# A change to a kernel

A Trainium2 kernel in Tile for eight cores. Each change is traced through the code before it is run; then its result is given, and at the end why.

## The inputs

From the reference program:

~~~python
kernel_name = 'mk_cond_resid_d4_seqx_r2_e942bf'
~~~

The reference program's inputs, by name, type and shape, before any split over the cores:

~~~text
x: bfloat16 [32, 128, 512]
cond_1024: bfloat16 [32, 512]
L0_cond_weight: bfloat16 [512, 512]
L1_cond_Wx: bfloat16 [512, 512]
L1_cond_Wh: bfloat16 [512, 512]
L1_cond_b: bfloat16 [512]
L2_cond_base_layer: bfloat16 [512, 512]
L2_cond_w1: bfloat16 [512, 512]
L2_cond_b1: bfloat16 [512]
L2_cond_w2: bfloat16 [512, 8192]
L2_cond_b2: bfloat16 [8192]
L2_cond_ln_g: bfloat16 [512]
L2_cond_ln_b: bfloat16 [512]
L3_cond_Wx: bfloat16 [512, 2048]
L3_cond_Wh: bfloat16 [512, 2048]
L3_cond_b: bfloat16 [2048]
~~~

## The kernel

This version passes the check below.

~~~python
from contextlib import ExitStack
import concourse.bass as bass
import concourse.tile as tile
from concourse import mybir
BF = mybir.dt.bfloat16
F32 = mybir.dt.float32
ALU = mybir.AluOpType
ACT = mybir.ActivationFunctionType
PSUM = bass.MemoryType.PSUM
DRAM = bass.MemoryType.DRAM
ORDERED = {mybir.EngineType.PE, mybir.EngineType.Activation, mybir.EngineType.DVE,
           mybir.EngineType.Pool}
NB = 8
T = 128
GROUPS = [list(range(8))]
BLOCKS = [4] * 6 + [8] * 13
OUTB = [16] * 7 + [8, 4, 2, 1, 1]
L0B = [4, 12] + [16] * 7
SMALL = 6
SPLIT = [1, 2, 1]
BANKS = ["fo|i|g", "fio|g", "fo|i|g"]
ORDER = ("0I1 0I2 0I6 0I4 0I7 0I5 0o0 0i0 2g0 0g0 2f0 2i0 0f0 1i0 2o0 0g2 2f2 1f2 0f2 2i2 0i2 1i2 0o2 2g2 0f1 0i1 0I0 "
         "2f1 1f1 0g1 1f0 2g1 1i1 2i1 1g0 0o1 1g1 1g2 2o1 2o2 1o0 0I3 1o2 1o1").split()
GATE = {"i": 0, "f": 1, "o": 2, "g": 3}
J0 = [sum(SPLIT[:i]) for i in range(len(SPLIT) + 1)]
def place(group, gate):
    return BANKS[group].replace("|", "").index(gate)
def input_shard_spec():
    return {
        "x": (("core_b", "hbm"), None, None),
        "L2_cond_w2": (None, ("core_b", "hbm")),
        "L2_cond_b2": (("core_b", "hbm"),),
    }
def kchunks(h):
    return h.rearrange("(k p) n -> p k n", p=128)
def kernel(tc, ins, outs):
    nc = tc.nc
    out = outs[0]
    x, cond = ins["x"], ins["cond_1024"]
    pid = nc.partition_id()
    es = ExitStack()
    with es:
        const = es.enter_context(tc.tile_pool(name="const", bufs=1))
        dram = es.enter_context(tc.tile_pool(name="dram", bufs=1, space=DRAM))
        recv = []
        for i, n in enumerate(BLOCKS):
            if i < SMALL:
                recv.append(const.tile([128, 8, 40 * n], BF, name=f"recv{i}"))
            else:
                recv.append(dram.tile([8, 128, 40 * n], BF, name=f"recv{i}"))
        land = [dram.tile([8, 128, 4 * n * NB], BF, name=f"land{i}") if n == 16 else
                const.tile([128, 8, 4 * n * NB], BF, name=f"land{i}") for i, n in enumerate(OUTB)]
        fac = const.tile([128, 8, 128], BF, name="fac")
        ident = const.tile([128, 128], BF, name="ident")
        nc.gpsimd.memset(ident[:], 1.0)
        nc.gpsimd.affine_select(out=ident[:], in_=ident[:], pattern=[[-1, 128]], compare_op=ALU.is_equal,
                                fill=0.0, base=0, channel_multiplier=1)
        hello = const.tile([8, 64], BF, name="hello")
        hellos = const.tile([8, 8, 64], BF, name="hellos")
        nc.gpsimd.memset(hello[:], 0.0)
        eps5 = const.tile([32, 1], F32, name="eps5")
        nc.vector.memset(eps5[:], 1e-5)
        ctx = dict(tc=tc, nc=nc, ins=ins, out=out, x=x, cond=cond, pid=pid, recv=recv, land=land, fac=fac,
                   ident=ident, eps5=eps5)
        with tc.collective(replica_groups=GROUPS, sems=2 + len(BLOCKS) + len(OUTB),
                           shared_outs=[t[:] for t in recv + land + [fac, hellos]]) as cc:
            ctx["cc"] = cc
            ctx["sem_fac"] = cc.sems[0]
            ctx["sem_blk"] = cc.sems[1:1 + len(BLOCKS)]
            ctx["sem_out"] = cc.sems[1 + len(BLOCKS):-1]
            def greet():
                cc.remote_dma_broadcast_einops(hellos[:], hello[:], remote_sem=cc.sems[-1], repeat="R p f -> S p R f")
            ctx["greet"] = greet
            with tc.If(pid >= 4) as cmp:
                recurrent(**ctx)
            with cmp.Else():
                front(**ctx)
            cc.wait_inc(cc.sems[-1], 16, acquire=[hellos[:]])
def load_vecs(nc, pool, ins, eng, names):
    n = sum(c for _, c in names)
    vec = pool.tile([n, 128], BF, name="vec")
    o = 0
    for nm, c in names:
        eng.dma_start(out=vec[o:o + c, :], in_=ins[nm].rearrange("(c p) -> c p", p=128))
        o += c
    return vec
def front(tc, nc, ins, out, x, cond, pid, recv, land, fac, ident, eps5, cc, sem_fac, sem_blk, sem_out, greet):
    es = ExitStack()
    with es:
        const = es.enter_context(tc.tile_pool(name="fconst", bufs=1))
        wk = es.enter_context(tc.tile_pool(name="fwk", bufs=2))
        ps1 = es.enter_context(tc.tile_pool(name="fps1", bufs=2, space=PSUM))
        psb = es.enter_context(tc.tile_pool(name="fpsb", bufs=5, space=PSUM))
        es.enter_context(tc.manual_schedule(engines=ORDERED))
        greet()
        cown = const.tile([NB, 512], BF, name="cown")
        nc.sync.dma_start(out=cown[:], in_=cond[bass.ds((pid % 4) * NB, NB), :])
        xa = const.tile([16, NB, 512], BF, name="xa")
        nc.sync.dma_start(out=xa[:], in_=x[:, 0:16, :].rearrange("b t f -> t b f"))
        def ldw(name, src, eng):
            t = const.tile([128, 4, 512], BF, name=name)
            eng.dma_start(out=t[:], in_=kchunks(ins[src]))
            return t
        W0 = ldw("W0", "L0_cond_weight", nc.sync)
        vec = load_vecs(nc, const, ins, nc.sync, (("L1_cond_b", 4), ("L3_cond_b", 16)))
        Wx1 = ldw("Wx1", "L1_cond_Wx", nc.sync)
        Wh1 = ldw("Wh1", "L1_cond_Wh", nc.sync)
        base = ldw("base", "L2_cond_base_layer", nc.sync)
        Wx3 = const.tile([128, 4, 2048], BF, name="Wx3")
        wv = kchunks(ins["L3_cond_Wx"])
        for y in "fiog":
            cs = slice(GATE[y] * 512, GATE[y] * 512 + 512)
            nc.sync.dma_start(out=Wx3[:, :, cs], in_=wv[:, :, cs])
        xb = const.tile([112, NB, 512], BF, name="xb")
        for h in range(2):
            nc.sync.dma_start(out=xb[:, 4 * h:4 * h + 4, :], in_=x[4 * h:4 * h + 4, 16:128, :].rearrange("b t f -> t b f"))
        snd = [const.tile([128, 8, 640], BF, name=f"snd{i}") for i in range(2)]
        eps8 = const.tile([128, 1], F32, name="eps8")
        nc.vector.memset(eps8[:], 1e-8)
        warm = const.tile([128, 1], F32, name="warm")
        nc.scalar.activation(warm[:], eps8[:], ACT.Sqrt)
        mask = const.tile([128, 2 * NB], F32, name="mask")
        nc.gpsimd.memset(mask[:], 1.0)
        nc.gpsimd.affine_select(out=mask[:], in_=mask[:], pattern=[[-8, 2 * NB]], compare_op=ALU.is_ge,
                                fill=0.0, base=0, channel_multiplier=1)
        nc.gpsimd.affine_select(out=mask[:], in_=mask[:], pattern=[[8, 2 * NB]], compare_op=ALU.is_ge,
                                fill=0.0, base=7, channel_multiplier=-1)
        pc = psb.tile([128, 512], F32, name="pc", tag="pb")
        pcb = pc[:].bitcast(BF)
        for c in range(4):
            nc.tensor.transpose(pcb[:, c * NB:(c + 1) * NB], cown[:, c * 128:(c + 1) * 128], ident[:NB, :NB])
        condT = const.tile([128, 4, NB], BF, name="condT")
        nc.vector.tensor_copy(out=condT[:], in_=pcb[:, 0:4 * NB].rearrange("p (c b) -> p c b", c=4))
        ysT = const.tile([128, 4, NB], F32, name="ysT")
        nc.vector.tensor_scalar(out=ysT[:], in0=condT[:], scalar1=float(512 ** -0.5), scalar2=None, op0=ALU.mult)
        ys2 = const.tile([128, 4, NB], BF, name="ys2")
        nc.vector.tensor_mul(out=ys2[:], in0=ysT[:], in1=ysT[:])
        xT = const.tile([128, 4, T, NB], BF, name="xT")
        x1T = const.tile([128, 4, T, NB], BF, name="x1T")
        h1T = const.tile([128, 4, T, NB], BF, name="h1T")
        def xpose_first():
            for h in range(2):
                p = psb.tile([128, 512], F32, name="px", tag="pb")
                pb = p[:].bitcast(BF)
                for b in range(4):
                    for c in range(4):
                        nc.tensor.transpose(pb[:, (b * 4 + c) * 16:(b * 4 + c) * 16 + 16], xa[:, 4 * h + b, c * 128:(c + 1) * 128], ident[:16, :16])
                (nc.scalar.copy if h else nc.vector.tensor_copy)(
                    out=xT[:, :, 0:16, 4 * h:4 * h + 4], in_=pb[:, 0:256].rearrange("p (b c t) -> p c t b", b=4, c=4))
        def xpose_rest(b):
            p = psb.tile([128, 512], F32, name="px", tag="pb")
            pb = p[:].bitcast(BF)
            for c in range(4):
                nc.tensor.transpose(pb[:, c * 112:(c + 1) * 112], xb[:, b, c * 128:(c + 1) * 128], ident[:112, :112])
            (nc.scalar.copy if b % 2 else nc.vector.tensor_copy)(
                out=xT[:, :, 16:128, b], in_=pb[:, 0:448].rearrange("p (c t) -> p c t", c=4))
        xpose_first()
        def bc_t(ap3, n):
            return ap3.unsqueeze(2).to_broadcast([128, 4, n, NB])
        fl = lambda a: a.rearrange("p t b -> p (t b)")
        l1ps = {}
        dT = const.tile([128, 4, NB], F32, name="dT")
        l0_starts = [sum(L0B[:i]) for i in range(len(L0B))]
        def l0_units(blk):
            t0, n = l0_starts[blk], L0B[blk]
            N = n * NB
            cell = {}
            def scale():
                xs = wk.tile([128, 4, 16, NB], BF, name="xs")
                cell["xs"] = xs
                nc.vector.tensor_tensor(out=xs[:, :, 0:n, :], in0=xT[:, :, t0:t0 + n, :], in1=bc_t(ysT[:], n), op=ALU.mult)
            def mm(o):
                if o == 0:
                    cell["ps"] = psb.tile([128, 512], F32, name="p0", tag="pb")
                for k in range(4):
                    nc.tensor.matmul(cell["ps"][:, o * N:(o + 1) * N], lhsT=W0[:, k, o * 128:(o + 1) * 128],
                                     rhs=fl(cell["xs"][:, k, 0:n, :]), start=(o == 0 and k == 0), stop=True, skip_group_check=True)
            def fin():
                tm = wk.tile([128, 4, 16, NB], F32, name="tm0")
                nc.vector.tensor_tensor(out=tm[:, :, 0:n, :], in0=cell["ps"][:, 0:4 * N].rearrange("p (c t b) -> p c t b", c=4, b=NB),
                                        in1=bc_t(dT[:], n), op=ALU.mult)
                nc.vector.tensor_tensor(out=x1T[:, :, t0:t0 + n, :], in0=tm[:, :, 0:n, :], in1=xT[:, :, t0:t0 + n, :], op=ALU.add)
            def l1b():
                p = ps1.tile([128, 4, 16, NB], F32, name="l1p")
                for t in range(t0, t0 + n):
                    l1ps[t] = (p, t - t0)
                cell["p"] = p
                nc.tensor.matmul(p[:, :, 0:n, :].rearrange("p c t b -> p c (t b)"), lhsT=ident[:],
                                 rhs=b1b[:].unsqueeze(2).to_broadcast([128, 4, N]), start=True, stop=True, skip_group_check=True)
            def l1m(o):
                for k in range(4):
                    nc.tensor.matmul(fl(cell["p"][:, o, 0:n, :]), lhsT=Wx1[:, k, o * 128:(o + 1) * 128], rhs=fl(x1T[:, k, t0:t0 + n, :]),
                                     start=False, stop=True, skip_group_check=True)
            u = [scale] + [lambda o=o: mm(o) for o in range(4)]
            f = [fin, l1b] + [lambda o=o: l1m(o) for o in range(4)]
            return u, f
        def l1_step(t):
            p, tt = l1ps[t]
            for o in range(4):
                for k in range(4):
                    rhs = condT[:, k, :] if t == 0 else h1T[:, k, t - 1, :]
                    nc.tensor.matmul(p[:, o, tt, :], lhsT=Wh1[:, k, o * 128:(o + 1) * 128], rhs=rhs,
                                     start=False, stop=True, skip_group_check=True)
            nc.scalar.activation(h1T[:, :, t, :], p[:, :, tt, :], ACT.Tanh)
        Aall = const.tile([128, 4, 128], BF, name="Aall")
        BT = const.tile([128, 2, 128], BF, name="BT")
        def factors():
            for h in range(2):
                nc.vector.tensor_copy(out=Aall[:, :, 64 * h:64 * h + 64], in_=fac[:, 4:6, :].rearrange("p l (c f) -> p (l c) f", c=2))
            pA = psb.tile([128, 512], F32, name="pA", tag="pb")
            pAb = pA[:].bitcast(BF)
            for l in range(2):
                nc.tensor.transpose(pAb[:, l * 128:(l + 1) * 128], fac[:, 6 + l, :], ident[:])
            nc.vector.tensor_copy(out=BT[:], in_=pAb[:, 0:256].rearrange("p (c j) -> p c j", c=2))
        def l2_units(bi, t0, n):
            cell = {}
            N = n * NB
            sb = snd[bi % 2][:].rearrange("p s f -> p (s f)")[:, 0:8 * 40 * n].rearrange("p (s f) -> p s f", s=8)
            xwv = sb[:, 4:8, 0:32 * n].rearrange("p l (g f) -> p g l f", g=16)
            x3v = sb[:, 4:8, 32 * n:40 * n].rearrange("p l (c f) -> p c l f", c=4)
            def wait():
                if bi >= 2:
                    cc.wait_inc(sem_blk[bi - 2], 8, acquire=[recv[bi - 2][:]])
            def add():
                x2 = wk.tile([128, 4, 128], BF, name="x2")
                cell["x2"] = x2
                for c in range(4):
                    v = lambda a: a[:, c, t0:t0 + n, :].rearrange("p t (l b) -> p l t b", b=2)
                    nc.vector.tensor_tensor(out=x2[:, c, 0:N].rearrange("p (l t b) -> p l t b", l=4, b=2), in0=v(x1T), in1=v(h1T), op=ALU.add)
            def low():
                if bi == 0:
                    cc.wait_inc(sem_fac, 8, acquire=[fac[:]])
                    factors()
                p = psb.tile([128, 512], F32, name="pl", tag="pb")
                for k in range(4):
                    nc.tensor.matmul(p[:, 0:N], lhsT=Aall[:, k, :], rhs=cell["x2"][:, k, 0:N], start=(k == 0), stop=(k == 3))
                lm = wk.tile([128, 2, 128], BF, name="lm")
                v = lambda a: a.rearrange("p (l t b) -> p l t b", l=4, b=2)
                for h in range(2):
                    m = mask[:, h * NB:(h + 1) * NB].rearrange("p (l b) -> p l b", b=2).unsqueeze(2).to_broadcast([128, 4, n, 2])
                    nc.vector.tensor_tensor(out=v(lm[:, h, 0:N]), in0=v(p[:, 0:N]), in1=m, op=ALU.mult)
                cell["lm"] = lm
            def mm(o):
                if o == 0:
                    cell["p2"] = psb.tile([128, 512], F32, name="p2", tag="pb")
                p2 = cell["p2"]
                for k in range(4):
                    nc.tensor.matmul(p2[:, o * N:(o + 1) * N], lhsT=base[:, k, o * 128:(o + 1) * 128], rhs=cell["x2"][:, k, 0:N],
                                     start=(o == 0 and k == 0), stop=True, skip_group_check=True)
            def lowmm():
                p2 = cell["p2"]
                for o in range(4):
                    nc.tensor.matmul(p2[:, o * N:(o + 1) * N], lhsT=BT[:, o // 2, :], rhs=cell["lm"][:, o % 2, 0:N],
                                     start=False, stop=True, skip_group_check=True)
                for c in range(4):
                    nc.vector.scalar_tensor_tensor(out=x3v[:, c], in0=cell["x2"][:, c, 0:N].rearrange("p (l f) -> p l f", l=4), scalar=2.0,
                                                   in1=p2[:, c * N:(c + 1) * N].rearrange("p (l f) -> p l f", l=4), op0=ALU.mult, op1=ALU.add)
            def l3(gate, o):
                G = GATE[gate]
                if o == 0:
                    cell["p3"] = psb.tile([128, 512], F32, name="p3", tag="pb")
                    nc.tensor.matmul(cell["p3"][:, 0:4 * N].rearrange("p (j f) -> p j f", j=4), lhsT=ident[:],
                                     rhs=b3b[:, G * 4:G * 4 + 4].unsqueeze(2).to_broadcast([128, 4, N]),
                                     start=True, stop=True, skip_group_check=True)
                p3 = cell["p3"]
                for k in range(4):
                    nc.tensor.matmul(p3[:, o * N:(o + 1) * N].rearrange("p (l f) -> p l f", l=4),
                                     lhsT=Wx3[:, k, G * 512 + o * 128:G * 512 + (o + 1) * 128],
                                     rhs=x3v[:, k], start=False, stop=True, skip_group_check=True)
                if o == 3:
                    for gi in range(len(SPLIT)):
                        g = 4 * J0[gi] + place(gi, gate) * SPLIT[gi]
                        (nc.scalar.copy if bi < 6 and gate in "ig" else nc.vector.tensor_copy)(
                            out=xwv[:, g:g + SPLIT[gi]],
                            in_=p3[:, J0[gi] * N:J0[gi + 1] * N].rearrange("p (j l f) -> p j l f", l=4, j=SPLIT[gi]))
            def send():
                pat = "R p (S f) -> S p R f" if bi < SMALL else "R p (S f) -> S R p f"
                cc.remote_dma_broadcast_einops(recv[bi][:], sb.rearrange("p s f -> p (s f)"), remote_sem=sem_blk[bi], rearrange=pat)
            u = [wait, add] + [lambda o=o: mm(o) for o in range(4)]
            u = u + [low, lowmm] if bi < 4 else u[:4] + [low] + u[4:] + [lowmm]
            u += [lambda g=g, o=o: l3(g, o) for g in "fiog" for o in range(4)] + [send]
            return u
        u, f = l0_units(0)
        W0q = const.tile([128, 4, 512], BF, name="W0q")
        u[0]()
        nc.vector.tensor_mul(out=W0q[:, 0], in0=W0[:, 0], in1=W0[:, 0])
        nc.gpsimd.tensor_mul(out=W0q[:, 1], in0=W0[:, 1], in1=W0[:, 1])
        nc.scalar.activation(W0q[:, 2], W0[:, 2], ACT.Square)
        nc.vector.tensor_mul(out=W0q[:, 3], in0=W0[:, 3], in1=W0[:, 3])
        for g in u[1:]:
            g()
        for s_ in snd:
            nc.gpsimd.memset(s_[:, 0:4, :], 0.0)
        pd = psb.tile([128, 512], F32, name="pd", tag="pb")
        for i, k in enumerate((0, 2, 3, 1)):
            for o in range(4):
                nc.tensor.matmul(pd[:, o * NB:(o + 1) * NB], lhsT=W0q[:, k, o * 128:(o + 1) * 128], rhs=ys2[:, k, :],
                                 start=(o == 0 and i == 0), stop=True, skip_group_check=True)
        pt = psb.tile([128, 512], F32, name="pt", tag="pb")
        ptb = pt[:].bitcast(BF)
        nc.tensor.transpose(ptb[:, 0:20], vec[:], ident[:20, :20])
        vT = const.tile([128, 20], F32, name="vT")
        nc.vector.tensor_copy(out=vT[:], in_=ptb[:, 0:20])
        b1b = const.tile([128, 4], BF, name="b1b")
        nc.vector.tensor_copy(out=b1b[:], in_=vT[:, 0:4])
        b3b = const.tile([128, 16], BF, name="b3b")
        nc.vector.tensor_copy(out=b3b[:], in_=vT[:, 4:20])
        dsq = const.tile([128, 4 * NB], F32, name="dsq")
        nc.scalar.activation(dsq[:], pd[:, 0:4 * NB], ACT.Sqrt, bias=eps8[:])
        nc.scalar.activation(warm[:], eps8[:], ACT.Tanh)
        nc.vector.reciprocal(out=dT[:].rearrange("p c b -> p (c b)"), in_=dsq[:])
        for g in f:
            g()
        u1, f1 = l0_units(1)
        starts = [sum(BLOCKS[:i]) for i in range(len(BLOCKS))]
        plan = {}
        def put(lo, hi, units):
            for i, un in enumerate(units):
                plan.setdefault(lo + i * (hi - lo) // len(units), []).append(un)
        S = lambda t: [lambda: l1_step(t)]
        xp = [lambda b=b: xpose_rest(b) for b in range(NB)]
        u2, f2 = l0_units(2)
        L = [l2_units(bi, starts[bi], BLOCKS[bi]) for bi in range(4)]
        head = S(0) + u1[:2] + S(1) + u1[2:4] + S(2) + u1[4:] + f1[:1] + S(3) + f1[1:]
        head += L[0][:6] + S(4) + L[0][6:7] + S(5) + L[0][7:8] + S(6) + L[0][8:] + S(7)
        head += L[1][:6] + S(8) + L[1][6:7] + S(9) + L[1][7:8] + S(10) + L[1][8:]
        for i in range(4):
            head += S(11 + i) + xp[2 * i:2 * i + 2]
        head += L[2][:6] + u2[:1] + L[2][6:7] + S(15) + L[2][7:8] + u2[1:2] + L[2][8:]
        head += L[3][:6] + u2[2:3] + L[3][6:7] + u2[3:5] + f2[:1] + L[3][7:8] + L[3][8:] + f2[1:]
        for blk in range(3, len(L0B)):
            u, f = l0_units(blk)
            t0 = l0_starts[blk]
            put(t0 - 13, t0 - 8, u)
            put(t0 - 8, t0 - 7, f[:1])
            put(t0 - 6, t0 - 1, f[1:])
        for bi in range(4, len(BLOCKS)):
            us = l2_units(bi, starts[bi], BLOCKS[bi])
            s = starts[bi] + BLOCKS[bi]
            put(s, s + (4 if bi < 6 else 5 if bi < 8 else 7), us)
        for un in head:
            un()
        for t in range(16, T + 64):
            if t < T:
                l1_step(t)
            for un in plan.get(t, []):
                un()
        for bi in range(len(BLOCKS) - 2, len(BLOCKS)):
            cc.wait_inc(sem_blk[bi], 8, acquire=[recv[bi][:]])
        ot = 0
        for i, n in enumerate(OUTB):
            cc.wait_inc(sem_out[i], 8, acquire=[land[i][:]])
            if n == 16:
                lt = wk.tile([128, 4, 512], BF, name="lt")
                nc.sync.dma_start(out=lt[:], in_=land[i][4:8].rearrange("l p f -> p l f"))
                lt = lt[:]
            else:
                lt = land[i][:, 4:8, :]
            cat = wk.tile([128, 4, 16, 32], BF, name="cat")
            lv = lt.rearrange("p l (c t u b) -> p c l t u b", c=4, u=4, b=2)
            cv = cat[:, :, 0:n, :].rearrange("p c t (u l b) -> p c l t u b", u=4, b=2)
            for c in range(4):
                if n == 1:
                    nc.vector.tensor_copy(out=cat[:, c, 0, :].rearrange("p (u l b) -> p u l b", u=4, b=2),
                                          in_=lv[:, c, :, 0].rearrange("p l u b -> p u l b"))
                else:
                    for l in range(4):
                        (nc.gpsimd if l % 2 and n > 4 else nc.vector).tensor_copy(out=cv[:, c, l], in_=lv[:, c, l])
            for t0 in range(0, n, 4):
                nt = min(4, n - t0)
                N = nt * 32
                rows = wk.tile([128, 512], BF, name="rows")
                for h in range(2):
                    p = psb.tile([128, 512], F32, name="po", tag="pb")
                    pb = p[:].bitcast(BF)
                    for c in range(2):
                        nc.tensor.transpose(pb[:N, c * 128:(c + 1) * 128], cat[:, 2 * h + c, t0:t0 + nt, :].rearrange("p t b -> p (t b)"), ident[:])
                    (nc.scalar.copy if h else nc.vector.tensor_copy)(out=rows[:N, 256 * h:256 * h + 256], in_=pb[:N, 0:256])
                nc.sync.dma_start(out=out[:, ot + t0:ot + t0 + nt, :].rearrange("b t f -> t b f"), in_=rows[:N])
            ot += n
def recurrent(tc, nc, ins, out, x, cond, pid, recv, land, fac, ident, eps5, cc, sem_fac, sem_blk, sem_out, greet):
    es = ExitStack()
    with es:
        const = es.enter_context(tc.tile_pool(name="rconst", bufs=1))
        wk = es.enter_context(tc.tile_pool(name="rwk", bufs=2))
        xin = es.enter_context(tc.tile_pool(name="rxin", bufs=3))
        spool = ExitStack()
        psb = spool.enter_context(tc.tile_pool(name="rpsb", bufs=2, space=PSUM))
        es.enter_context(tc.manual_schedule(engines=ORDERED))
        greet()
        condr = const.tile([32, 512], BF, name="condr")
        nc.sync.dma_start(out=condr[:], in_=cond[:, :])
        w1 = const.tile([128, 4, 512], BF, name="w1")
        w1v = kchunks(ins["L2_cond_w1"])
        for k in range(4):
            nc.sync.dma_start(out=w1[:, k, :], in_=w1v[:, k, :])
        vec = load_vecs(nc, const, ins, nc.scalar, (("L2_cond_ln_g", 4), ("L2_cond_ln_b", 4), ("L2_cond_b1", 4)))
        b2 = const.tile([1, 2048], BF, name="b2")
        nc.sync.dma_start(out=b2[:], in_=ins["L2_cond_b2"].rearrange("(o n) -> o n", o=1))
        w2 = const.tile([128, 4, 2048], BF, name="w2")
        w2v = kchunks(ins["L2_cond_w2"])
        for k in range(3):
            nc.sync.dma_start(out=w2[:, k, :], in_=w2v[:, k, :])
        for c in range(2):
            nc.sync.dma_start(out=w2[:, 3, 1024 * c:1024 * c + 1024], in_=w2v[:, 3, 1024 * c:1024 * c + 1024])
        cown = const.tile([NB, 512], BF, name="cown")
        for u in range(4):
            nc.sync.dma_start(out=cown[2 * u:2 * u + 2, :], in_=cond[bass.ds((pid % 4) * 2 + 8 * u, 2), :])
        warm = const.tile([32, 1], F32, name="warm")
        nc.scalar.activation(warm[:], eps5[:], ACT.Sqrt)
        ones = const.tile([1, 32], BF, name="ones")
        nc.vector.memset(ones[:], 1.0)
        xm = const.tile([128, 8, 2, NB, 8], BF, name="xm")
        nc.gpsimd.memset(xm[:, 4:8], 0.0)
        st = const.tile([32, 6], F32, name="bst")
        nc.vector.bn_stats(out=st[:], in_=condr[:])
        mv = const.tile([32, 2], F32, name="mv")
        nc.vector.bn_aggr(out=mv[:], in_=st[:])
        r0 = const.tile([32, 1], F32, name="rstd0")
        nc.scalar.activation(r0[:], mv[:, 1:2], ACT.Sqrt, bias=eps5[:])
        nc.scalar.activation(warm[:], eps5[:], ACT.Gelu)
        rstd = const.tile([32, 1], F32, name="rstd")
        nc.vector.reciprocal(out=rstd[:], in_=r0[:])
        ae = const.tile([32, 512], BF, name="ae")
        nc.vector.tensor_scalar(out=ae[:], in0=condr[:], scalar1=mv[:, 0:1], scalar2=rstd[:, 0:1],
                                op0=ALU.subtract, op1=ALU.mult)
        scr = [psb.tile([128, 512], F32, name="scr", tag="pb")]
        sb0 = scr[0][:].bitcast(BF)
        nc.tensor.transpose(sb0[:, 0:12], vec[:], ident[:12, :12])
        for c in range(4):
            nc.tensor.transpose(sb0[:, 32 + c * 32:64 + c * 32], ae[:, c * 128:(c + 1) * 128], ident[:32, :32])
        vT = const.tile([128, 12], F32, name="vT")
        nc.vector.tensor_copy(out=vT[:], in_=sb0[:, 0:12])
        aeT = const.tile([128, 4, 32], BF, name="aeT")
        for c in range(4):
            nc.vector.tensor_scalar(out=aeT[:, c, :], in0=sb0[:, 32 + c * 32:64 + c * 32], scalar1=vT[:, c:c + 1],
                                    scalar2=vT[:, 4 + c:5 + c], op0=ALU.mult, op1=ALU.add)
        ph = psb.tile([128, 512], F32, name="scr", tag="pb")
        for o in range(4):
            for k in range(4):
                nc.tensor.matmul(ph[:, o * 32:(o + 1) * 32], lhsT=w1[:, k, o * 128:(o + 1) * 128], rhs=aeT[:, k, :],
                                 start=(o == 0 and k == 0), stop=True, skip_group_check=True)
        hT = const.tile([128, 4, 32], BF, name="hT")
        for o in range(4):
            nc.scalar.activation(hT[:, o, :], ph[:, o * 32:(o + 1) * 32], ACT.Gelu, bias=vT[:, 8 + o:9 + o])
        nc.scalar.activation(warm[:], eps5[:], ACT.Sigmoid)
        pw = [psb.tile([128, 8, 4, NB], F32, name=f"pw{c}") for c in range(2)]
        w2p = w2[:].rearrange("p k (c j r) -> p k c r j", c=2, r=8)
        b2p = b2[:].rearrange("o (c j r) -> o c r j", c=2, r=8)
        for k in range(-1, 4):
            for c in range(2):
                for r in range(8):
                    if k < 0:
                        nc.tensor.matmul(pw[c][:, r], lhsT=b2p[:, c, r, :], rhs=ones[:], start=(r == 0), stop=True, skip_group_check=True)
                    else:
                        nc.tensor.matmul(pw[c][:, r], lhsT=w2p[:, k, c, r, :], rhs=hT[:, k, :],
                                         start=False, stop=True, skip_group_check=True)
        for c in range(2):
            nc.vector.tensor_copy(out=xm[:, 0:4, c].rearrange("p s b r -> p r s b"), in_=pw[c][:])
        cc.remote_dma_broadcast_einops(fac[:], xm[:].rearrange("p s c b r -> p (s c b r)"), remote_sem=sem_fac,
                                       rearrange="R p (S f) -> S p R f")
        Wh = const.tile([128, 4, 2048], BF, name="Wh")
        wv = kchunks(ins["L3_cond_Wh"])
        nc.gpsimd.memset(Wh[0:1, :, 0:1], 0.0)
        for k in range(4):
            nc.sync.dma_start(out=Wh[:, k, :], in_=wv[:, k, :])
        pc = psb.tile([128, 512], F32, name="scr", tag="pb")
        pcb = pc[:].bitcast(BF)
        for c in range(4):
            nc.tensor.transpose(pcb[:, c * NB:(c + 1) * NB], cown[:, c * 128:(c + 1) * 128], ident[:NB, :NB])
        condT = const.tile([128, 4, NB], BF, name="condT")
        nc.vector.tensor_copy(out=condT[:], in_=pcb[:, 0:4 * NB].rearrange("p (c b) -> p c b", c=4))
        spool.close()
        psg = es.enter_context(tc.tile_pool(name="rpsg", bufs=1, space=PSUM))
        NG = len(SPLIT)
        bank = {}
        for g in range(NG):
            for part in BANKS[g].split("|"):
                tl_ = psg.tile([128, len(part), SPLIT[g], NB], F32, name=f"G{g}{part}")
                for i, y in enumerate(part):
                    bank[g, y] = (tl_, i, part)
        C = [const.tile([128, SPLIT[g] * NB, 2], F32, name=f"C{g}") for g in range(NG)]
        FI = [const.tile([128, 2, SPLIT[g] * NB, 2], F32, name=f"FI{g}") for g in range(NG)]
        D1 = [const.tile([128, SPLIT[g] * NB, 2], F32, name=f"D1{g}") for g in range(NG)]
        for g in range(NG):
            nc.vector.memset(FI[g][:], 0.0)
            nc.vector.memset(C[g][:], 0.0)
        hs = const.tile([128, 4, T, NB], BF, name="hs")
        x3c = const.tile([128, 4, T, NB], BF, name="x3c")
        xblk = {}
        def arrive(bi, t0):
            n = BLOCKS[bi]
            cc.wait_inc(sem_blk[bi], 8, acquire=[recv[bi][:]])
            if bi < SMALL:
                xblk[bi] = recv[bi][:, 0:4, :]
            else:
                t = xin.tile([128, 4, 640], BF, name="xin")
                nc.sync.dma_start(out=t[:, :, 0:40 * n], in_=recv[bi][0:4].rearrange("R p f -> p R f"))
                xblk[bi] = t[:, :, 0:40 * n]
            for c in range(4):
                src = xblk[bi][:, :, (32 + 2 * c) * n:(34 + 2 * c) * n].rearrange("p R (t b) -> p t R b", b=2)
                nc.gpsimd.tensor_copy(out=x3c[:, c, t0:t0 + n, :].rearrange("p t (R b) -> p t R b", R=4), in_=src)
        flatb = [(g, part) for g in range(NG) for part in BANKS[g].split("|")]
        def step(t, bi, tl):
            xw = xblk[bi][:, :, 0:32 * BLOCKS[bi]].rearrange("p R (g t b) -> p R g t b", g=16, b=2)
            started = set()
            left = {(g, x): NG for g in range(NG) for x in "fiog"}
            sg = {}
            flat = lambda a: a.rearrange("p j b -> p (j b)")
            def init(g, part):
                if (g, part) in started:
                    return
                started.add((g, part))
                i0 = J0[g] * 4 + place(g, part[0]) * SPLIT[g]
                nc.tensor.matmul(bank[g, part[0]][0][:].rearrange("p x j (R b) -> p R (x j) b", b=2), lhsT=ident[:],
                                 rhs=xw[:, :, i0:i0 + SPLIT[g] * len(part), tl, :],
                                 start=True, stop=True, skip_group_check=True)
            for un in ORDER:
                g, x, s = int(un[0]), un[1], int(un[2])
                if x == "I":
                    init(*flatb[s])
                    continue
                n, j0 = SPLIT[g], J0[g]
                tile_, pos, part = bank[g, x]
                init(g, part)
                for j in range(n):
                    col = GATE[x] * 512 + (j0 + j) * 128
                    for k in range(J0[s], J0[s + 1]):
                        nc.tensor.matmul(tile_[:, pos, j, :], lhsT=Wh[:, k, col:col + 128],
                                         rhs=condT[:, k, :] if t == 0 else hs[:, k, t - 1, :],
                                         start=False, stop=True, skip_group_check=True)
                left[(g, x)] -= 1
                joint = bank[g, "f"][2] == bank[g, "i"][2]
                done = left[(g, x)] == 0
                if joint and x in "fi" and left[(g, "f")] == 0 and left[(g, "i")] == 0:
                    nc.scalar.activation(FI[g][:, :, :, 1], tile_[:, 0:2].rearrange("p x j b -> p x (j b)"), ACT.Sigmoid)
                elif not joint and x in "fi" and done:
                    nc.scalar.activation(FI[g][:, "fi".index(x), :, 1], flat(tile_[:, pos]), ACT.Sigmoid)
                elif x == "g" and done:
                    nc.scalar.activation(D1[g][:, :, 0], flat(tile_[:, pos]), ACT.Tanh)
                elif x == "o" and done:
                    sg[g] = wk.tile([128, n * NB], F32, name=f"o{g}")
                    nc.scalar.activation(sg[g][:], flat(tile_[:, pos]), ACT.Sigmoid)
                if x in ("fi" if joint else "f") and left[(g, "f")] == 0 and (not joint or left[(g, "i")] == 0):
                    nc.vector.tensor_tensor(out=D1[g][:, :, 1], in0=FI[g][:, 0, :, 1], in1=C[g][:, :, 1], op=ALU.mult)
                if x in "fig" and not any(left[(g, y)] for y in "fig"):
                    nc.vector.tensor_tensor_scan(out=C[g][:].rearrange("p e two -> p (e two)"),
                                                 data0=FI[g][:, 1].rearrange("p e two -> p (e two)"),
                                                 data1=D1[g][:].rearrange("p e two -> p (e two)"), initial=0.0,
                                                 op0=ALU.mult, op1=ALU.add)
                if not any(left[(g, y)] for y in "fiog"):
                    th = wk.tile([128, n * NB], F32, name=f"th{g}")
                    nc.scalar.activation(th[:], C[g][:, :, 1], ACT.Tanh)
                    nc.vector.tensor_tensor(out=hs[:, j0:j0 + n, t, :], in0=sg[g][:].rearrange("p (j b) -> p j b", b=NB),
                                            in1=th[:].rearrange("p (j b) -> p j b", b=NB), op=ALU.mult)
        def out_block(i, t0, n):
            y = const.tile([128, 4, n * NB], BF, name=f"y{i}")
            fl = lambda a: a[:, :, t0:t0 + n, :].rearrange("p c t b -> p c (t b)")
            (nc.gpsimd if n > 2 else nc.vector).tensor_tensor(out=y[:], in0=fl(x3c), in1=fl(hs), op=ALU.add)
            cc.remote_dma_broadcast_einops(land[i][:], y[:].rearrange("p c f -> p (c f)"), remote_sem=sem_out[i],
                                           repeat="R p f -> S R p f" if n == 16 else "R p f -> S p R f")
        t, oi, ot = 0, 0, 0
        arrive(0, 0)
        starts = [sum(BLOCKS[:i]) for i in range(len(BLOCKS) + 1)]
        for bi, n in enumerate(BLOCKS):
            if bi + 1 < len(BLOCKS):
                arrive(bi + 1, starts[bi + 1])
            for tl in range(n):
                step(t, bi, tl)
                t += 1
                if t == ot + OUTB[oi]:
                    out_block(oi, ot, OUTB[oi])
                    ot += OUTB[oi]
                    oi += 1
        cc.wait_inc(sem_fac, 8, acquire=[fac[:]])
        for i in range(len(OUTB)):
            cc.wait_inc(sem_out[i], 8, acquire=[land[i][:]])
~~~

## The check

Each version is built for the chip and then run in the instruction-level simulator with its race detector on. The run must end, and the outputs must be finite and agree with the reference within bounds. A version can fail by a data race, a semaphore race, a deadlock, NaN or inf, wrong values, a read of memory that it has not written, or a refusal by the build. The simulator fills memory that was never written with NaN and refuses most reads of bytes that still belong to an earlier tile. Tile gives a tile its slot at its first write; tiles of one tag take their slots in the order in which the code first writes them, while other ready work may be reordered; a deadlock over slots is found when the kernel is built.

## Change 1, to the kernel above

~~~diff
--- before.py
+++ after.py
@@ -277,7 +277,7 @@
                 pat = "R p (S f) -> S p R f" if bi < SMALL else "R p (S f) -> S R p f"
                 cc.remote_dma_broadcast_einops(recv[bi][:], sb.rearrange("p s f -> p (s f)"), remote_sem=sem_blk[bi], rearrange=pat)
             u = [wait, add] + [lambda o=o: mm(o) for o in range(4)]
-            u = u + [low, lowmm] if bi < 4 else u[:4] + [low] + u[4:] + [lowmm]
+            u += [low, lowmm]
             u += [lambda g=g, o=o: l3(g, o) for g in "fiog" for o in range(4)] + [send]
             return u
         u, f = l0_units(0)
@@ -311,40 +311,70 @@
         nc.vector.reciprocal(out=dT[:].rearrange("p c b -> p (c b)"), in_=dsq[:])
         for g in f:
             g()
-        u1, f1 = l0_units(1)
         starts = [sum(BLOCKS[:i]) for i in range(len(BLOCKS))]
-        plan = {}
-        def put(lo, hi, units):
-            for i, un in enumerate(units):
-                plan.setdefault(lo + i * (hi - lo) // len(units), []).append(un)
-        S = lambda t: [lambda: l1_step(t)]
-        xp = [lambda b=b: xpose_rest(b) for b in range(NB)]
-        u2, f2 = l0_units(2)
-        L = [l2_units(bi, starts[bi], BLOCKS[bi]) for bi in range(4)]
-        head = S(0) + u1[:2] + S(1) + u1[2:4] + S(2) + u1[4:] + f1[:1] + S(3) + f1[1:]
-        head += L[0][:6] + S(4) + L[0][6:7] + S(5) + L[0][7:8] + S(6) + L[0][8:] + S(7)
-        head += L[1][:6] + S(8) + L[1][6:7] + S(9) + L[1][7:8] + S(10) + L[1][8:]
-        for i in range(4):
-            head += S(11 + i) + xp[2 * i:2 * i + 2]
-        head += L[2][:6] + u2[:1] + L[2][6:7] + S(15) + L[2][7:8] + u2[1:2] + L[2][8:]
-        head += L[3][:6] + u2[2:3] + L[3][6:7] + u2[3:5] + f2[:1] + L[3][7:8] + L[3][8:] + f2[1:]
-        for blk in range(3, len(L0B)):
-            u, f = l0_units(blk)
-            t0 = l0_starts[blk]
-            put(t0 - 13, t0 - 8, u)
-            put(t0 - 8, t0 - 7, f[:1])
-            put(t0 - 6, t0 - 1, f[1:])
-        for bi in range(4, len(BLOCKS)):
-            us = l2_units(bi, starts[bi], BLOCKS[bi])
-            s = starts[bi] + BLOCKS[bi]
-            put(s, s + (4 if bi < 6 else 5 if bi < 8 else 7), us)
-        for un in head:
-            un()
-        for t in range(16, T + 64):
-            if t < T:
-                l1_step(t)
-            for un in plan.get(t, []):
-                un()
+        due = [30.0 + 2.04 * s - (1.5 if i < SMALL else 4.5) for i, s in enumerate(starts)]
+        tasks = []
+        def task(unit, dur, deps, deadline, first=0.0):
+            tasks.append((unit, dur, deps, deadline, first))
+            return len(tasks) - 1
+        block_of = [bi for bi, n in enumerate(BLOCKS) for _ in range(n)]
+        def step_due(t):
+            bi = block_of[t]
+            return due[bi] - (5.0 if BLOCKS[bi] == 4 else 8.0) - 0.9 * (starts[bi] + BLOCKS[bi] - 1 - t)
+        ready = {}
+        steps = {}
+        xps = [task(lambda b=b: xpose_rest(b), 0.16, [], step_due(16) - 6 + 0.3 * b, 30.3) for b in range(NB)]
+        for blk in range(len(L0B)):
+            if blk:
+                u, f = l0_units(blk)
+                t0, n = l0_starts[blk], L0B[blk]
+                d = step_due(t0) - 1
+                prev = [task(u[0], 0.0, [(i, 0.8) for i in xps] + [(fi, 0.0)] if blk > 1 else [], d - 6, d - 10)]
+                for i in range(4):
+                    prev.append(task(u[1 + i], 0.0033 * n * NB, [(prev[-1], 0.8 if i == 0 else 0.0)], d - 5))
+                fi = task(f[0], 0.0, [(prev[-1], 0.25)], d - 2)
+                prev = task(f[1], 0.0033 * n * NB, [(fi, 1.6)] + ([(steps[l0_starts[blk - 1] - 1], 0.5)] if blk > 1 else []), d)
+                for i in range(4):
+                    prev = task(f[2 + i], 0.0033 * n * NB, [(prev, 0.0)], d)
+                ready[t0] = prev
+            for t in range(l0_starts[blk], l0_starts[blk] + L0B[blk]):
+                deps = [(ready[t], 0.0)] if t in ready else []
+                if t:
+                    deps.append((steps[t - 1], 0.455))
+                steps[t] = task(lambda t=t: l1_step(t), 0.405, deps, step_due(t), 19.0)
+        last, sent = None, {}
+        for bi, n in enumerate(BLOCKS):
+            us = l2_units(bi, starts[bi], n)
+            w = 0.0033 * n * NB
+            deps = [(steps[starts[bi] + n - 1], 0.5)] + ([(last, 0.0)] if last is not None else [])
+            a = task(us[1], 0.0, deps, due[bi] - 4)
+            prev = a
+            for i in range(4):
+                prev = task(us[2 + i], w, [(prev, 0.6 if i == 0 else 0.0)], due[bi] - 3.5)
+            lo = task(us[6], w, [(prev, 0.0)], due[bi] - 3, 24.0)
+            wa = task(us[0], 0.0, [(lo, 0.0)] + ([(sent[bi - 2], 2.0)] if bi > 1 else []), due[bi] - 3)
+            lm = task(us[7], w, [(lo, 0.55), (wa, 0.0)], due[bi] - 2.5)
+            prev = lm
+            for i in range(16):
+                prev = task(us[8 + i], w, [(prev, 0.85 if i == 0 else 0.0)], due[bi] - 0.5, 22.0 + 1.6 * (i // 4))
+                if i == 11:
+                    last = prev
+            sent[bi] = task(us[24], 0.0, [(prev, 0.6)], due[bi])
+        done, now, left = {}, 19.0, set(range(len(tasks)))
+        while left:
+            best = None
+            for i in left:
+                if any(j not in done for j, _ in tasks[i][2]):
+                    continue
+                r = max([tasks[i][4]] + [done[j] + lat for j, lat in tasks[i][2]])
+                key = (max(r, now), tasks[i][3], i)
+                if best is None or key < best[0]:
+                    best = (key, i)
+            (start, _, _), i = best
+            tasks[i][0]()
+            now = start + tasks[i][1]
+            done[i] = now
+            left.remove(i)
         for bi in range(len(BLOCKS) - 2, len(BLOCKS)):
             cc.wait_inc(sem_blk[bi], 8, acquire=[recv[bi][:]])
         ot = 0
~~~

### Trace

1. The diff, hunk by hunk.
 - `u += [low, lowmm]`: every block's unit list becomes wait, add, mm0..3, low, lowmm, 16 × l3, send. It touches tags `pb`, `x2`, `lm`, the `snd` buffers and `sem_blk`.
 - Removed: the hand order `head`, `plan`, `put`, and the final `for t in range(16, T + 64)`.
 - Added: a task list with durations, dependencies and deadlines, and a greedy loop that calls each unit at build time. It touches the emission order of `xpose_rest`, `l0_units`, `l1_step` and `l2_units` on the front cores: PSUM tags `pb` (5 banks) and `l1p` (2), SBUF tags `xs`, `tm0`, `x2`, `lm`, buffers `xT`, `x1T`, `h1T`, `snd`, and semaphores `sem_fac`, `sem_blk`.
 - No instruction body changes; the recurrent side is untouched.

2. Python and indices. `BLOCKS` sums to 6·4 + 13·8 = 128, so `block_of[t]` covers t = 0..127. `l0_starts` is 0, 4, 16, 32, ..., 112. `u` has 5 entries, used as 0 and 1..4; `f` has 6, used as 0, 1, 2..5. `us` has 2 + 4 + 2 + 16 + 1 = 25 entries: us[0] wait, us[1] add, us[2..5] mm, us[6] low, us[7] lowmm, us[8..23] l3, us[24] send. The use matches. In the u[0] dependencies, `... + [(fi, 0.0)] if blk > 1 else []` covers the whole sum, so block 1 has an empty list and `fi` is not read before it is set. All dependencies are earlier task numbers, so the loop always finds a task and each unit is called once. Closed.

3. Is any data read before it is written?
 - Block 1 scales `xT` at t = 4..15, written by `xpose_first()` earlier. Blocks 2 and up depend on all eight `xps`, which write 16..127.
 - l1 step 0 reads `condT` and l1p of block 0, filled by `for g in f: g()`. Step 4 depends on `ready[4]`, the last l1m of block 1; step 112 on `ready[112]`. The others chain through `steps[t - 1]`, so h1T[t-1] is written. `l1ps[t]` is set in l1b, emitted earlier in that chain.
 - add of block bi depends on `steps[starts[bi] + n - 1]`: step 3 for bi 0, 63 for bi 10, 127 for bi 18. Those follow the `fin` that writes x1T. Closed.
 - `factors()` runs in low of block 0. Block 1 starts after l3 number 11 of block 0, so `Aall` and `BT` exist.

4. Does moving `wait` behind add, mm and low expose `snd`? The first `snd` write in a block is the `scalar_tensor_tensor(out=x3v...)` in lowmm; add writes x2, mm writes p2, low writes lm. Task `lm` depends on `wa`, and `wa` depends on `lo` and `sent[bi - 2]`. For bi = 2: send(0), wait on sem_blk[0], then the write to snd[0]. For bi = 10: send(8), wait sem_blk[8], write. For bi = 18: send(16), wait sem_blk[16], write. The relative order send, wait, overwrite is the one in the old list.

5. Are the waits complete? For bi = 2..18 the sems 0..16 are waited once each; 17 and 18 come after the loop. Each has threshold 8 and one sender set. `sem_fac` is waited once, in low(0). No double or lost wait, and no semaphore is reused.

6. Could a wait block a send that others need? `wa(bi)` can now be emitted before send(bi-1). It waits only for send(bi-2) on all front cores, which run the same emission order and issue it before. `sem_fac` comes from the recurrent side, where the fac broadcast precedes the first `arrive`. No cycle.

7. Slots of `l1p` (2 banks). f[1] of block blk depends on `steps[l0_starts[blk - 1] - 1]`. For blk 2 that is step 3, the last reader of block 0's tile; for blk 3, step 15, the last of block 1's; for blk 8, step 95, the last of block 6's. So at most two tiles are live when the third is first written. Block 1 needs no release.

8. Slots of `xs`, `tm0`, `x2`, `lm` (2 each). u[0] of blk ≥ 2 follows fin of the previous block, after that block's mm(3). x2 and lm end in lowmm, while the next block's add follows l3 number 11. One x2 is live at most.

9. Slots of `pb` (5 banks): which tiles are live together?
 - p0: from mm(0) to fin, one, as u[0] of the next block follows `fi`.
 - p2: from mm(0) to lowmm, one.
 - p3: one per gate. Block bi+1 may start after the o gate of block bi, so the g gate of bi can overlap with p2 of bi+1. Ready l3 units of bi have the earlier deadline, so two p3 at most.
 - px or pl: written and read inside one unit.
 The sum is 1 + 1 + 2 + 1 = 5 in the worst case, equal to the pool.

10. Would a tile held across many later ones stall the tag? In the new order p0 may stay live over p2, pl and four p3. The old head had this too: u2[1:2] writes p0, then come L[2][8:] (four p3), L[3][:6] (p2) and L[3][6:7] (pl) before f2[:1]. Six later tiles were first written while p0 lived, so slots come from whichever is free, not by strict rotation. The count of five settles it.

11. PSUM bits. Each `pb` tile and each `l1p` tile is 512 fp32, one 2 KiB bank, as the Trainium skill's PSUM page sizes a bank. That page says a first matmul clears bits over its whole bank on the quadrants it writes, so interleaved groups that each carry `start=True` on the same quadrants must not share one. The interleaved groups p0, p2, p3, l1p hold different tiles. Within p2 only o == 0 and k == 0 carries `start=True`; lowmm follows with `start=False`. Within l1p the bias matmul starts, then l1m and the steps add. The order inside each bank is kept by the chains.

12. send(bi) follows l3 15 of bi; by then the copies of the four gates have filled all 16 xw groups, and lowmm has filled `x3v`. Block 0's g gate is held until 26.8, but block 1 writes the other `snd` buffer, and block 2's lowmm follows `sent[0]` through `wa`, so `snd` buffers alternate without overlap. Each recv buffer is distinct.

13. Weighing. The change is a reordering of unchanged units at build time. The riskiest access is lowmm's write into snd[bi % 2] now that `wait` is no longer first; `(wa, 0.0)` in the dependencies of `lm` closes it. The next is the pb count at five of five, which holds. The forecast is a pass, with a residue for slots.

Verdict before the run: it passes the check (chance of passing: 84 in 100).

### Result

The version passed the check.

## Why change 1 passed

A near version deadlocked:

~~~text
concourse.bass_interp.DeadlockException: Deadlock detected!
Tile xs_14220 (needed by I-14221, InstTensorTensor from kernel.py::171) is waiting for a slot of tag 'xs' (without tag= or offset=, a tile's tag is its name) of pool 'fwk' (bufs=2); all of that tag's slots are held by xs_14216, xs_14218.
If the tiles on a line above must be live at the same time, raise bufs= for their tag or give some of them another tag.
Core 0, ins I-14223, InstTensorTensor from kernel.py::171 deadlocked waiting for instruction I-14221, InstTensorTensor from kernel.py::171 to start in instruction I-14223
[cut]
~~~

From that version to this one:

~~~diff
--- before.py
+++ after.py
@@ -330,5 +330,5 @@
                 t0, n = l0_starts[blk], L0B[blk]
                 d = step_due(t0) - 1
-                prev = [task(u[0], 0.0, [(i, 0.8) for i in xps] if blk > 1 else [], d - 6)]
+                prev = [task(u[0], 0.0, [(i, 0.8) for i in xps] + [(fi, 0.0)] if blk > 1 else [], d - 6, d - 10)]
                 for i in range(4):
                     prev.append(task(u[1 + i], 0.0033 * n * NB, [(prev[-1], 0.8 if i == 0 else 0.0)], d - 5))
@@ -343,5 +343,5 @@
                     deps.append((steps[t - 1], 0.455))
                 steps[t] = task(lambda t=t: l1_step(t), 0.405, deps, step_due(t), 19.0)
-        last = None
+        last, sent = None, {}
         for bi, n in enumerate(BLOCKS):
             us = l2_units(bi, starts[bi], n)
@@ -353,5 +353,6 @@
                 prev = task(us[2 + i], w, [(prev, 0.6 if i == 0 else 0.0)], due[bi] - 3.5)
             lo = task(us[6], w, [(prev, 0.0)], due[bi] - 3, 24.0)
-            lm = task(us[7], w, [(lo, 0.55)], due[bi] - 2.5)
+            wa = task(us[0], 0.0, [(lo, 0.0)] + ([(sent[bi - 2], 2.0)] if bi > 1 else []), due[bi] - 3)
+            lm = task(us[7], w, [(lo, 0.55), (wa, 0.0)], due[bi] - 2.5)
             prev = lm
             for i in range(16):
@@ -359,6 +360,5 @@
                 if i == 11:
                     last = prev
-            wa = task(us[0], 0.0, [(prev, 0.0)], due[bi])
-            task(us[24], 0.0, [(wa, 0.0), (prev, 0.6)], due[bi])
+            sent[bi] = task(us[24], 0.0, [(prev, 0.6)], due[bi])
         done, now, left = {}, 19.0, set(range(len(tasks)))
         while left:
~~~

The place that could most easily break is tag `xs`: pool `fwk` has `bufs=2`, while `scale` runs once for each of nine L0 blocks. Only calls to `mm` release a tile, and the greedy loop decides when those calls are emitted.

The near version gave `u[0]` no dependency beyond `xps`, no release time and duration 0.0. Once the transposes were placed, several scales could be picked in one gap before any of their matmuls. The message shows it: tiles xs_14216, xs_14218 and xs_14220 lie two numbers apart, and I-14221, which needs the third, and I-14223, which waits for I-14221, are both `InstTensorTensor` from one line. Two tiles held both slots. DVE is in `ORDERED`, so the third scale held up every DVE instruction behind it. Likely the matmuls that would free xs_14216 stood on PE behind work needing that later DVE output; the message is cut before it names that link.

Here `+ [(fi, 0.0)]` puts each scale from block 2 on after the previous block's `fin`, and so after all four of its `mm` units. The older tile's readers are emitted before the next scale. `d - 10` also stops all scales from becoming ready at once, though the dependency alone gives the order.

The deciding rule, two slots per tag and a tile waiting for one, comes from the code and the message.

On a chip. No chip run of this version is shown, and a pass in the simulator leaves that open.

The trace in hindsight. The forecast was right. Step 8 decided it: `u[0]` of blk ≥ 2 follows `fin` of the previous block, which is exactly the line the near version lacked.

Step 6 is false in "It waits only for send(bi-2) on all front cores": `wait_inc` by default executes nothing and holds no engine; later accesses to `recv[bi - 2]` wait. What `(wa, 0.0)` does give, through `sent[bi - 2]`, is that `send` is emitted before `snd` is overwritten. Step 13 is therefore false in tying the risk to `snd` to the moved `wait`: its `acquire=` names only `recv[bi - 2]`, so `wait` guarded no access to `snd` in either order, and only the emission order of `send` before the overwrite matters there.

Step 9 rests partly on a guess, that deadlines keep at most two p3 tiles live; the pass settles that `pb` does not deadlock. The other counts hold: 25 units, 128 steps, 26.8, and the six later tiles in step 10.

To carry over. When a build-time scheduler chooses emission order, check for every pool tag that a new tile's first write cannot be emitted while `bufs` older tiles still have readers left to emit. A zero-duration task with no dependency on those readers is the first to examine.
